# A change to a kernel

A Trainium2 kernel in raw Bass. Each change is traced through the code before it is run; then its result is given, and at the end why.

## The inputs

From the reference program:

~~~python
kernel_name = 'mk_xattn_ffn_d1_seqx_r4_0aba3b'
~~~

The reference program's inputs, by name, type and shape:

~~~text
x: float32 [32, 128, 256]
ctx_1024: float32 [32, 128, 256]
L0_xattn_Wq: float32 [256, 256]
L0_xattn_bq: float32 [256]
L0_xattn_Wk: float32 [256, 256]
L0_xattn_bk: float32 [256]
L0_xattn_Wv: float32 [256, 256]
L0_xattn_bv: float32 [256]
L0_xattn_Wd: float32 [256, 256]
L0_xattn_bd: float32 [256]
L0_ffn_w_red: float32 [256, 16]
L0_ffn_wg: float32 [8, 16]
L0_ffn_W1: float32 [8, 256, 512]
L0_ffn_b1: float32 [8, 512]
L0_ffn_W2: float32 [8, 512, 256]
L0_ffn_b2: float32 [8, 256]
~~~

## The kernel

This version passes the check below. Parts that the changes do not touch are left out, as marked.

~~~python
import concourse.bass as bass
from concourse import mybir
from contextlib import ExitStack
P = 128
C = 256
NH = 16
HD = C // NH
NT = 32
NTOK = NT * P
NE = 8
HID = 512
NG = 16
KC = C // P
KH = HID // P
# ... lines 15 to 29 stand in the diff
R1 = 20
NH1 = R1 // 2
S1 = (R1 * P - NE * (P - 1)) // P + 1
S2 = NS - S1
# ... lines 34 to 36 left out
LAST = NT + 6
FIRST = NT - 1
HOLD = NT - CR
# ... lines 40 to 58 stand in the diff
    return 0 <= s < NS
def build(nc, x, ctx_in, Wq, bq, Wk, bk, Wv, bv, Wd, bd, w_red, wg, W1, b1, W2, b2, out):
    f32, bf16, i32 = mybir.dt.float32, mybir.dt.bfloat16, mybir.dt.int32
    ALU, ACT, AX = mybir.AluOpType, mybir.ActivationFunctionType, mybir.AxisListType.X
    qkv_scr = nc.dram_tensor("qkv_scr", [NT, P, NH, W3], f32, kind="Internal").ap()
    row_scr = nc.dram_tensor("row_scr", [NTOK, ROW], f32, kind="Internal").ap()
    es = ExitStack()
    with es:
        def sb(name, shape, dt=f32):
            return es.enter_context(nc.sbuf_tensor(name, shape, dt))
        S = {n: es.enter_context(nc.semaphore(n)) for n in SEMS}
        w1b = sb("w1b", [P, NE, W1W])
# ... lines 71 to 74 left out
        wT = wA[:, :].rearrange("p (a n) -> p a n", a=KC)
        wD = sb("wD", [P, KC, EXT])
        gate = wT[:, :, 3 * C:3 * C + NE]
        bqkv = sb("bqkv", [P, 3, C])
        bdb = sb("bdb", [P, EXT])
        bdc = sb("bdc", [P, KC])
        ones = sb("ones", [P, P], bf16)
        ident = sb("ident", [P, P])
        mask = sb("mask", [P, NB])
        half = sb("half", [P, 1])
        half8 = sb("half8", [P, NE])
# ... lines 86 to 93 left out
        pid = sb("pid", [P, 1])
        seg = sb("seg", [P, NE, NT])
        seg_a = sb("seg_a", [P, NE, R1])
# ... lines 97 to 104 stand in the diff
        pad = sb("pad", [P, 3, 4 * C])
        kx = sb("kx", [P, 2, NH * P])
        ax = sb("ax", [P, NH * P])
        a2 = [sb(f"a2{k}", [P, C]) for k in range(2)]
        mx = sb("mx", [P, NH])
        sm = sb("sm", [P, NH])
        rsm = sb("rsm", [P, NH])
        oT = sb("oT", [P, KC, P])
# ... lines 113 to 123 stand in the diff
        gsc = sb("gsc", [P, CR, NE])
        def bank(name):
            return es.enter_context(nc.psum_tensor(name, [P, 512], f32))
        bT, bQ, bKV, bO, bY, bA, bL, bX = (bank(n) for n in ("bT", "bQ", "bKV", "bO", "bY", "bA", "bL", "bX"))
# ... lines 128 to 133 left out
        wst = [x0[:, 2048 + 512 * w:2560 + 512 * w].rearrange("p (a c) -> p a c", a=KC) for w in range(4)]
        wrp, wrT = (b2b[:, k * C:(k + 1) * C].rearrange("p (a c) -> p a c", a=KC) for k in range(2))
        wrc = b2b[:, 4 * C:5 * C].rearrange("p (a c) -> p a c", a=KC)
        bdm = b2b[:, 5 * C:6 * C].rearrange("p (a c) -> p a c", a=KC)
        wgT = sb("wgT", [NG, NE])
        wsum = sb("wsum", [NG, 1])
        wgb, wgs = (b2b[:, 2 * C + k * P:2 * C + (k + 1) * P] for k in range(2))
# ... lines 141 to 147 stand in the diff
        ids = sb("ids", [P, NSP], i32)
        texp = sb("texp", [P, NSP], i32)
        ohe = oh[:, :, :].rearrange("p n e -> p e n")
        ohe_a = oh[:, 0:R1, :].rearrange("p n e -> p e n")
        def early(o, *shape):
            t = r0[:, o:o + (shape[0] if len(shape) == 1 else shape[0] * shape[1])]
# ... lines 154 to 168 left out
        selr = [x0[:, 1152 * k:1152 * (k + 1)].bitcast(bf16).rearrange("p (r n) -> p r n", n=SELR)[:, :, 0:NH2]
                for k in range(2)]
        selk = [x0[:, 2304 + 720 * k:3024 + 720 * k].bitcast(bf16)[:, 0:3 * S2P * NH2]
# ... lines 172 to 179 left out
        ig = [sb(f"ig{k}", [P, 1], i32) for k in range(RB)]
        isc = [sb(f"isc{k}", [P, 1], i32) for k in range(YR)]
        gr = [r0[:, k * ROW:(k + 1) * ROW] for k in range(RB)]
        yo = [r0[:, RB * ROW + k * C:RB * ROW + (k + 1) * C] for k in range(YR)]
# ... lines 184 to 189 stand in the diff
        bH = [bKV, bL]
        def spread_heads(in_):
            return in_.unsqueeze(2).broadcast_to((P, NH, NB, HD))
        def block(t):
# ... lines 194 to 204 stand in the diff
            eng.dma_start(wst[3], Wd.rearrange("(a p) c -> p a c", p=P)).then_inc(S["ld_w3"], 16)
            eng.dma_start(bdb[:, 0:C], bd.rearrange("(o n) -> o n", o=1).broadcast_to((P, C))).then_inc(S["ld_bd"], 16)
            eng.dma_start(b1s[:, :], b1.rearrange("e (k p) -> (e k) p", p=P)).then_inc(S["ld_b1"], 16)
        def expert(eng, m, lo, hi):
            n = m % NE
            if m < NE:
                eng.dma_start(w1b[:, n, lo * HID:hi * HID].rearrange("p (k h) -> p k h", h=HID),
                              W1[n].rearrange("(k p) h -> p k h", p=P)[:, lo:hi, :]).then_inc(S["ld_moe"], 16)
            else:
                lo, hi = 2 * lo, 2 * hi
# ... lines 215 to 239 stand in the diff
                if live(a):
                    eng.wait_ge(S[f"st_q{a % 2}"], (a // 2 + 1) * 16)
                    if a > 1:
                        eng.wait_ge(S["kx"], a - 1)
                        eng.wait_ge(S["pad"], a - 1)
# ... lines 245 to 250 left out
                if 0 <= m < B2_PARTS:
                    if m == 0:
                        eng.wait_ge(S["gxs"], 1)
                    h = NE * C // B2_PARTS
                    eng.dma_start(b2b[:, m * h:(m + 1) * h], b2.rearrange("e c -> (e c)").rearrange("(o n) -> o n", o=1)
                                  [:, m * h:(m + 1) * h].broadcast_to((P, h))).then_inc(S["ld_b2"], 16)
# ... lines 257 to 264 stand in the diff
            eng.memset(ve[:, :], 1.0).then_inc(S["filled"], 1)
            eng.wait_ge(S["filled"], 1)
            eng.affine_select(out=ident[:, :], in_=ident[:, :], compare_op=ALU.not_equal, fill=1.0,
                              base=0, pattern=[[-1, P]], channel_multiplier=1).then_inc(S["ident"], 1)
            eng.memset(wrp, 0.0).then_inc(S["pad0"], 1)
            eng.memset(half8[:, :], -0.5)
        def pool_constants(eng):
            eng.iota(io_r1[:, :], [[1, P]], base=0, channel_multiplier=0, allow_small_or_imprecise_dtypes=True)
            eng.iota(io_k1[:, :], [[P, NSP]], base=0, channel_multiplier=0,
                     allow_small_or_imprecise_dtypes=True).then_inc(S["iotas"], 1)
            eng.memset(pad[:, :, :], 0.0).then_inc(S["zeroed"], 1)
# ... lines 276 to 292 left out
        def pool_norm(eng):
            eng.wait_ge(S["filled"], 2)
            eng.wait_ge(S["nmax"], 1)
# ... lines 296 to 329 stand in the diff
                        done, count = PIECES[t - ROUTE - 1]
                        eng.wait_ge(S[done], count)
                    eng.tensor_tensor(block(kx[:, z % 2, :]), spread_heads(ql[z % 2][:, :, 0:HD]), mask_b,
                                      ALU.mult).then_inc(S["kx"], 1)
                if live(v):
# ... lines 335 to 347 stand in the diff
                    eng.wait_ge(S[f"st_r{k}"], len(range(k, R1, CR)) * 16)
            if a == S1:
                eng.wait_ge(S["idg"], 1)
                eng.wait_ge(S["ids"], 1)
                for k in range(CR):
                    eng.wait_ge(S[f"st_r{k}"], len(range(k, NT, CR)) * 16)
            if slotted(a):
                k = a % RB
# ... lines 356 to 382 stand in the diff
        def weight_copy(eng, k, w):
            eng.wait_ge(S["wtr"], k + 1)
            dst = wD[:, :, 0:C] if w == 3 else wT[:, :, (2, 0, 1)[w] * C:((2, 0, 1)[w] + 1) * C]
# ... lines 386 to 392 stand in the diff
            eng.tensor_reduce(nr2[:, :], wgs.rearrange("p (e g) -> p e g", e=NE), AX,
                              ALU.add).then_inc(S["nr2"], 1)
            eng.wait_ge(S["nr2"], 1)
            eng.tensor_scalar(nrm[:, :], nr2[:, :], 1e-8, None, ALU.max).then_inc(S["nmax"], 1)
            eng.wait_ge(S["wrt"], 1)
            eng.tensor_reduce(wsum[:, :], bY[0:NG, 0:C], AX, ALU.add, negate=True).then_inc(S["ctr0"], 1)
# ... lines 399 to 404 stand in the diff
            eng.tensor_tensor(gate, bY[:, C:C + KC * NE].rearrange("p (a e) -> p a e", a=KC),
                              nri[:, :].unsqueeze(1).broadcast_to((P, KC, NE)), ALU.mult).then_inc(S["gate"], 1)
            eng.wait_ge(S["ident"], 1)
            eng.tensor_reduce(mask[:, :], ident[:, :].rearrange("p (x b) -> p b x", b=NB), AX,
                              ALU.add).then_inc(S["mask"], 1)
        def expand(eng, s1):
            eng.wait_ge(S["tr_a"], s1 + 1)
            if s1 > 0:
# ... lines 413 to 423 stand in the diff
                    eng.wait_ge(S["mx"], s0 + 1)
                    eng.tensor_tensor(lg, lg, mx[:, :].unsqueeze(2).broadcast_to((P, NH, NH)),
                                      ALU.subtract).then_inc(S["lsub"], 1)
                if live(w):
                    eng.wait_ge(S["wd"], w + 1)
# ... lines 429 to 474 stand in the diff
                    eng.wait_ge(S["sm"], s0 + 1)
                    eng.reciprocal(rsm[:, :], sm[:, :]).then_inc(S["rsm"], 1)
                    if s0 > 1:
                        eng.wait_ge(S["tr_a"], s0 - 1)
                    eng.wait_ge(S["rsm"], s0 + 1)
# ... lines 480 to 495 left out
        def heads(t, k):
            return t.rearrange("p (j d) -> p d j" if k == 0 else "p (j d) -> p j d", d=HD)
# ... lines 498 to 612 left out
                eng.tensor_scalar(texp[:, S1:NS], tsum, float(NE - 1), None, ALU.min).then_inc(S["texp"], 1)
# ... lines 614 to 619 left out
                eng.tensor_tensor(ids[:, S1:NS], emp, inv, ALU.add).then_inc(S["ids"], 1)
# ... lines 621 to 636 left out
                eng.tensor_copy(gT[n % 2][:, :, :], bT[:, 0:C].rearrange("p (a c) -> p a c", a=KC)).then_inc(S["gT"], 1)
        def vector_down(eng, s):
# ... lines 639 to 641 left out
            if slotted(b):
                k = b % YR
                eb = eng.value_load(texp[0:1, b:b + 1], min_val=0, max_val=NE - 1)
                eng.reciprocal(rsc[b % 2], gr[b % RB][:, SC:SC + 1]).then_inc(S["rsc"], 1)
                eng.wait_ge(S["down"], b + 1)
                eng.tensor_tensor(yb[b % 2], bQ[:, 0:C], b2b[:, bass.ds(eb * C, C)], ALU.add).then_inc(S["yb"], 1)
                eng.wait_ge(S["yb"], b + 1)
# ... lines 649 to 655 stand in the diff
                eng.wait_ge(S["rs"], k + (0, 7)[w])
            eng.activation(junk[:, :], in_, ACT.Identity, scale=-1.0 / C,
                           accum_out=nm[:, w:w + 1]).then_inc(S[f"nm{w}"], 1)
            eng.wait_ge(S[f"nm{w}"], k + 1)
# ... lines 660 to 675 stand in the diff
                          .broadcast_to((P, NE * NG))).then_inc(S["ld_g"], 16)
            with nc.allow_non_contiguous_dma("wg transposed and bd by columns, 384 elements"):
                eng.dma_start(wgT[:, :], wg.rearrange("e g -> g e")).then_inc(S["ld_g"], 16)
                eng.dma_start(bdc[:, :], bd.rearrange("(a p) -> p a", p=P)).then_inc(S["ld_bc"], 16)
            eng.wait_ge(S["filled"], 2)
# ... lines 681 to 710 stand in the diff
                    if z > 2:
                        eng.wait_ge(S["pvo"], z - 2)
                    eng.activation(pad[:, z % 3, :].rearrange("p (w l i) -> p w l i", w=2, l=NH)[:, :, :, 0:HD],
                                   ql[z % 2][:, :, HD:].rearrange("p l (w i) -> p w l i", w=2),
                                   ACT.Copy).then_inc(S["pad"], 1)
                if live(s0):
                    eng.wait_ge(S["lsub"], s0 + 1)
                    if s0 > 0:
                        eng.wait_ge(S["norm"], s0)
                    eng.activation(pr, bL[:, 0:C], ACT.Exp, scale=HD ** -0.5).then_inc(S["exp"], 1)
                if t == NT + 2:
                    for s in SLOTS_AT[NT + 1]:
# ... lines 723 to 739 stand in the diff
                        eng.wait_ge(S["wd"], s1)
                    eng.activation(oT[:, :, :].rearrange("p m (i b) -> p m i b", i=NH),
# ... lines 742 to 747 stand in the diff
            for d in range(HOLD, NT):
# ... lines 749 to 754 stand in the diff
                eng.wait_ge(S["up"], a + 1)
                if a > 1:
                    eng.wait_ge(S["down"], a - 1)
                for k in range(KH):
                    i_ = eng.activation(hT[a % 2][:, k, :], bH[a % 2][:, k * P:(k + 1) * P], ACT.Gelu,
                                        bias=w1s[a % 2][:, KC * HID + k:KC * HID + k + 1])
                i_.then_inc(S["gel"], 1)
        def fill(eng, n, bank_=bX):
# ... lines 763 to 769 stand in the diff
                                       wst[w][:, a, c * P:(c + 1) * P], ident[:, :])
            i_.then_inc(S["wtr"], 1)
        def tensor_setup(eng):
# ... lines 773 to 816 stand in the diff
                    for r in range(4):
                        l = 8 * m + 2 * r + s
                        i_ = eng.matmul(out_[32 * r:32 * (r + 1), m * P:(m + 1) * P],
                                        stat[:, 32 * l - 16 * s:32 * l - 16 * s + 32],
                                        moving[:, l * P:(l + 1) * P], start=(s == 0), stop=(s == 1))
            return i_
# ... lines 823 to 830 stand in the diff
                    eng.wait_ge(S["kx"], s0 + 1)
                    eng.wait_ge(S["pad"], s0 + 1)
                    if s0 > 0:
                        eng.wait_ge(S["exp"], s0)
                    blocks(eng, bL, pad[:, s0 % 3, 0:2 * C], kx[:, s0 % 2, :]).then_inc(S["qk"], 1)
                if t == ROUTE + 2:
                    eng.wait_ge(S["cnt_r"], 1)
                if live(w):
                    if w > 0:
                        eng.wait_ge(S["x2"], w)
                    else:
                        eng.wait_ge(S["gxs"], 1)
                        eng.wait_ge(S["wT"], 4)
                    eng.wait_ge(S["oT"], w + 1)
                    for k in range(KC):
                        i_ = eng.matmul(bY[:, 0:EXT], oT[:, k, :], wD[:, k, :], start=(k == 0), stop=(k == KC - 1))
# ... lines 847 to 870 stand in the diff
                    eng.wait_ge(S["x2"], w + 1)
                    tensor_counts_a(eng)
                if t == ROUTE + 7:
                    tensor_inverse_a(eng)
                if live(s1):
                    if s1 > 0:
                        eng.wait_ge(S["oT"], s1)
# ... lines 878 to 883 left out
                    tensor_rows(eng, s)
                if t < 4:
# ... lines 886 to 891 stand in the diff
                eng.wait_ge(S["ax"], s1)
            if t == ROUTE + 8:
                eng.wait_ge(S["idg_a"], 1)
            for k in range(KC):
                i_ = eng.transpose(bA[:, k * P:(k + 1) * P], a2[s1 % 2][:, k * P:(k + 1) * P], ident[:, :])
            i_.then_inc(S["tr_a"], 1)
        def tensor_gate(eng):
            eng.wait_ge(S["bdm"], 1)
            eng.wait_ge(S["ld_b1"], 16)
            eng.wait_ge(S["ld_w3"], 16)
            for k in range(KC):
                eng.matmul(bY[:, 304:304 + NE], bdm[:, k, :], gate[:, k, :], start=(k == 0), stop=(k == KC - 1))
            for c in range(KC):
                for k in range(KC):
                    eng.matmul(bY[:, 320 + c * NE:320 + (c + 1) * NE], wst[3][:, k, c * P:(c + 1) * P], gate[:, k, :],
                               start=(k == 0), stop=(k == KC - 1))
            eng.transpose(bY[:, 352:352 + NE * KH], b1s[:, :], ident[0:NE * KH, 0:NE * KH]).then_inc(S["gx"], 1)
# ... lines 909 to 913 left out
        def tensor_inverse_a(eng):
            for n in range(R1):
# ... lines 916 to 918 left out
                i_ = eng.matmul(bA[:, C:C + 2 * S1], selr_a[k][:, :, n % NH1],
# ... lines 920 to 928 left out
        def tensor_inverse(eng):
            eng.wait_ge(S["oT"], NT)
            for n in range(NT):
# ... lines 932 to 934 left out
                i_ = eng.matmul(bO[:, 0:3 * S2P], selr[k][:, :, n % NH2],
# ... lines 936 to 938 left out
        def tensor_up(eng, s):
            a = s - 2
            if slotted(a):
# ... lines 942 to 949 left out
                for k in range(KH):
                    for c in range(KC):
                        i_ = eng.matmul(bH[a % 2][:, k * P:(k + 1) * P],
                                        w1s[a % 2][:, c * HID + k * P:c * HID + (k + 1) * P],
                                        gT[a % 2][:, c, :], start=(c == 0), stop=(c == KC - 1))
                i_.then_inc(S["up"], 1)
# ... lines 956 to 969 stand in the diff
            if b == 0:
                eng.wait_ge(S["texp_a"], 1)
                eng.wait_ge(S["ld_moe"], MOE)
            if b == S1:
                eng.wait_ge(S["texp"], 1)
            if slotted(b):
# ... lines 976 to 981 left out
                for k in range(KH):
                    i_ = eng.matmul(bQ[:, 0:C], hT[b % 2][:, k, :],
# ... lines 984 to 986 left out
        rv_a, rv = [0], [0]
# ... lines 988 to 1007 left out
                vector_down(eng, s)
        @engines.scalar
# ... lines 1010 to 1015 stand in the diff
            tensor_setup(eng)
            tensor_attention(eng)
# ... lines 1018 to 1040 left out
~~~

## The check

Each version is built for the chip and then run in the instruction-level simulator with its race detector on. The run must end, and the outputs must be finite and agree with the reference within bounds. A version can fail by a data race, a semaphore race, a deadlock, NaN or inf, wrong values, a read of memory that it has not written, or a refusal by the build. The simulator fills memory that was never written with NaN and refuses most reads of bytes that still belong to an earlier tile.

## Change 1, to the kernel above

~~~diff
--- before.py
+++ after.py
@@ -15,15 +15,18 @@
 NS = NT + NE - 1
 NSP = NS + 1
 EXT = C + NE
-SC = 2 * C + NE
-ROW = SC + 1
+SC = EXT
+RS = EXT + 1
+NB_ = EXT + 2
+ROW = EXT + 3
 EPS = 1e-5
 W1W = KC * HID + KH
 NB = P // NH
 W3 = 3 * HD
-XR = 10
+XR = 12
+CT = 6
 CR = 5
-RB = 5
+RB = 6
 YR = 4
 LAGSB = 4
 NH2 = NT // 2
@@ -40,19 +43,19 @@
 ROUTE = R1 + 4
 SLOTS_AT = {t: (t - FIRST,) for t in range(FIRST, LAST + 1)}
 NEXT = LAST + 1 - FIRST
-EARLY_IN = 3
-HALVES_IN = 3
+EARLY_IN = 2
+HALVES_IN = 1
 MOE = 16 * (EARLY_IN + 2 * (2 * NE - EARLY_IN))
 B2_IN = HALVES_IN + 2 * (2 * NE - EARLY_IN)
 B2_PARTS = 4
 SELR = NH2 + 2
 PIECES = (("oh_a", 1), ("rv_a", 5), ("rv_a", 10), ("rv_a", 13), ("texp_a", 1), ("selk_a", 1), ("taken_a", 1))
-SEMS = ("ld_x0 ld_x1 ld_c0 ld_c1 st_q0 st_q1 ld_q0 ld_q1 st_r0 st_r1 st_r2 st_r3 st_r4 ld_w0 ld_w1 ld_w2 ld_w3 ld_g ld_b ld_bd "
+SEMS = ("ld_x0 ld_x1 ld_x2 ld_c0 ld_c1 ld_c2 st_q0 st_q1 ld_q0 ld_q1 st_r0 st_r1 st_r2 st_r3 st_r4 ld_w0 ld_w1 ld_w2 ld_w3 ld_g ld_b ld_bd "
         "ld_b1 ld_bc ld_moe ld_b2 pad0 filled ident iotas const zeroed mask nmax gpow wrt ctr0 ctr bdm gmm gate gx gxs "
-        "wtr wT gsq nr2 wide xn tr_in tr_c xT cT qq kv kvad qad xb kx pad qk mx lsub exp sm rsm norm tr_a ax pvo oT wd x2 x2n gm gsub "
-        "scaled score nm0 nm1 va0 va1 ve0 ve1 pw rs oh cnt rv selr selp selk invmm texp idg ids ig isc yo yb "
+        "wtr wT wqs wqc gsq nr2 wide tr_in xT qq kv kvad qad xb kx pad qk mx lsub exp sm rsm norm tr_a ax pvo oT wd x2 nb gm gsub "
+        "scaled score nm0 nm1 va0 va1 ve0 ve1 pw rs rsd oh cnt rv selr selp selk invmm texp idg ids ig isc yo yb "
         "oh_a cnt_a cnt_r rv_a selr_a selp_a selk_a invmm_a texp_a idg_a taken_a "
-        "gat0 gat1 gat2 gat3 gat4 sca0 sca1 sca2 sca3 w1s gT rsc up gtr gel down").split()
+        "gat0 gat1 gat2 gat3 gat4 gat5 xg sca0 sca1 sca2 sca3 w1s gT rsc up gtr gel down").split()
 def live(t):
     return 0 <= t < NT
 def slotted(s):
@@ -97,8 +100,8 @@
         one8 = sb("one8", [P, NE])
         taken = sb("taken", [P, NE])
         xt = sb("xt", [P, XR, EXT])
-        ct = sb("ct", [P, 4, C])
-        xn = sb("xn", [P, C])
+        ct = sb("ct", [P, CT, C])
+        qsum = sb("qsum", [P, KC])
         xcT = sb("xcT", [P, 4, P])
         qkv = [sb(f"qkv{k}", [P, NH, W3]) for k in range(2)]
         ql = [sb(f"ql{k}", [P, NH, W3]) for k in range(2)]
@@ -113,11 +116,10 @@
         cat = [sb(f"cat{k}", [P, ROW]) for k in range(CR)]
         junk = sb("junk", [P, C])
         nm, va = (sb(n, [P, 2]) for n in ("nm", "va"))
-        ve = sb("ve", [P, 3])
-        rs = [sb(f"rs{k}", [P, 3]) for k in range(3)]
-        nb = [sb(f"nb{k}", [P, 2]) for k in range(3)]
+        ve = sb("ve", [P, 2])
+        rs = [sb(f"rs{k}", [P, 2]) for k in range(3)]
         eps2 = sb("eps2", [P, 2])
-        half3 = sb("half3", [P, 3])
+        half2 = sb("half2", [P, 2])
         gm = sb("gm", [P, 1])
         ge = sb("ge", [P, NE])
         glog = sb("glog", [P, NT, NE])
@@ -141,7 +143,7 @@
         nr2, nrm, nri = (sb(n, [P, NE]) for n in ("nr2", "nrm", "nri"))
         warm = sb("warm", [P, 2])
         b1s = sb("b1s", [NE * KH, P])
-        r0 = sb("r0", [P, RB * ROW + (YR + 1) * C])[:, :]
+        r0 = sb("r0", [P, 3800])[:, :]
         r1 = sb("r1", [P, 2 * W1W + C])[:, :]
         oh = sb("oh", [P, NT, NE], bf16)
         idg = sb("idg", [P, NSP], i32)
@@ -184,6 +186,7 @@
         w1s = [r1[:, k * W1W:(k + 1) * W1W] for k in range(2)]
         hT = [wA[:, k * HID:(k + 1) * HID].rearrange("p (k c) -> p k c", k=KH) for k in range(2)]
         gT = [wA[:, 2 * HID + k * C:2 * HID + (k + 1) * C].rearrange("p (a c) -> p a c", a=KC) for k in range(2)]
+        xg = [r0[:, RB * ROW + (YR + 1 + k) * C:RB * ROW + (YR + 2 + k) * C] for k in range(2)]
         yb = [r0[:, RB * ROW + YR * C:RB * ROW + (YR + 1) * C], r1[:, 2 * W1W:2 * W1W + C]]
         held = sb("held", [P, 2])
         rsc = [sb(f"rsc{k}", [P, 1])[:, :] for k in range(2)]
@@ -194,11 +197,8 @@
             return t.rearrange("p (l b i) -> p l b i", l=NH, b=NB)
         mask_b = mask[:, :].unsqueeze(1).unsqueeze(3).broadcast_to((P, NH, NB, HD))
         def sync_setup(eng):
-            eng.dma_start(xt[:, 0:2, 0:C], x[0:2].rearrange("n p c -> p n c")).then_inc(S["ld_x0"], 16)
-            for w, src in ((1, Wk), (2, Wv)):
+            for w, src in ((1, Wk), (2, Wv), (0, Wq)):
                 eng.dma_start(wst[w], src.rearrange("(a p) c -> p a c", p=P)).then_inc(S[f"ld_w{w}"], 16)
-            eng.dma_start(ct[:, 0:2, :], ctx_in[0:2].rearrange("n p c -> p n c")).then_inc(S["ld_c0"], 16)
-            eng.dma_start(wst[0], Wq.rearrange("(a p) c -> p a c", p=P)).then_inc(S["ld_w0"], 16)
             for k, src in enumerate((bk, bv, bq)):
                 eng.dma_start(bqkv[:, k, :], src.rearrange("(o n) -> o n", o=1).broadcast_to((P, C))
                               ).then_inc(S["ld_b"], 16)
@@ -215,25 +215,26 @@
                 eng.dma_start(w2[:, (n * KH + lo) * C:(n * KH + hi) * C].rearrange("p (k c) -> p k c", c=C),
                               W2[n].rearrange("(k p) c -> p k c", p=P)[:, lo:hi, :]).then_inc(S["ld_moe"], 16)
         def sync_attention(eng):
-            for t in range(-1, LAST + 1):
+            for t in range(-3, LAST + 1):
                 a, g = t, t - 7
                 if live(a):
                     eng.wait_ge(S["qad"], a + 1)
                     eng.dma_start(qkv_scr[a], qkv[a % 2][:, :, :]).then_inc(S[f"st_q{a % 2}"], 16)
                 if live(g):
-                    eng.wait_ge(S["x2n"], g + 1)
+                    eng.wait_ge(S["nb"], g + 1)
+                    eng.wait_ge(S["rsd"], g + 1)
                     eng.wait_ge(S["score"], g + 1)
                     eng.dma_start(row_scr[g * P:(g + 1) * P, :], cat[g % CR][:, :]).then_inc(S[f"st_r{g % CR}"], 16)
-                n = t + 3
+                n = t + 5
                 if live(n) and n % 2 == 0:
                     if n >= XR:
                         eng.wait_ge(S["x2"], n - XR + 2)
+                    if n >= CT:
+                        eng.wait_ge(S["tr_in"], n - CT + 2)
                     eng.dma_start(xt[:, n % XR:n % XR + 2, 0:C], x[n:n + 2].rearrange("n p c -> p n c")
-                                  ).then_inc(S[f"ld_x{n // 2 % 2}"], 16)
-                    if n >= 4:
-                        eng.wait_ge(S["tr_c"], n - 2)
-                    eng.dma_start(ct[:, n % 4:n % 4 + 2, :], ctx_in[n:n + 2].rearrange("n p c -> p n c")
-                                  ).then_inc(S[f"ld_c{n // 2 % 2}"], 16)
+                                  ).then_inc(S[f"ld_x{n // 2 % 3}"], 16)
+                    eng.dma_start(ct[:, n % CT:n % CT + 2, :], ctx_in[n:n + 2].rearrange("n p c -> p n c")
+                                  ).then_inc(S[f"ld_c{n // 2 % 3}"], 16)
                 if t == -1:
                     for m in range(EARLY_IN):
                         expert(eng, m, 0, KC)
@@ -257,8 +258,7 @@
         def pool_setup(eng):
             eng.memset(ident[:, :], 0.0).then_inc(S["filled"], 1)
             eng.memset(half[:, :], -0.5)
-            eng.memset(half3[:, 0:2], -0.5)
-            eng.memset(half3[:, 2:3], 0.5)
+            eng.memset(half2[:, :], -0.5)
             eng.memset(eps2[:, :], EPS)
             eng.memset(nm[:, :], 0.0)
             eng.memset(va[:, :], 0.0)
@@ -296,34 +296,34 @@
             eng.tensor_tensor(nri[:, :], nrm[:, :], half8[:, :], ALU.pow).then_inc(S["gpow"], 1)
         def pool_attention(eng):
             for t in range(-1, LAST + 1):
-                n, v, d, z = t + 1, t - 1, t - 6, t - 2
+                n, v, d, z = t + 1, t - 2, t - 6, t - 2
                 if live(n) or live(d):
                     if live(n):
                         eng.wait_ge(S["ve0"], n + 1)
                         if n > 2:
-                            eng.wait_ge(S["xn"], n - 2)
                             eng.wait_ge(S["qad"], n - 2)
                     if live(d):
                         eng.wait_ge(S["ve1"], d + 1)
                         if d > 2:
-                            eng.wait_ge(S["x2n"], d - 2)
+                            eng.wait_ge(S["nb"], d - 2)
                             if d - 3 < HOLD:
                                 eng.wait_ge(S["score"], d - 2)
                             else:
                                 eng.wait_ge(S["scaled"], d - 2 - HOLD)
-                    eng.tensor_tensor(rs[t % 3][:, :], ve[:, :], half3[:, :], ALU.pow).then_inc(S["pw"], 1)
-                    eng.wait_ge(S["pw"], t + 2)
-                    eng.tensor_tensor(nb[t % 3][:, :], nm[:, :], rs[t % 3][:, 0:2], ALU.mult).then_inc(S["rs"], 1)
+                    eng.tensor_tensor(rs[t % 3][:, :], ve[:, :], half2[:, :], ALU.pow).then_inc(S["rs"], 1)
+                if live(d):
+                    eng.wait_ge(S["rs"], t + 2)
+                    eng.tensor_copy(cat[d % CR][:, RS:RS + 1], rs[t % 3][:, 1:2]).then_inc(S["rsd"], 1)
                 if t == -1:
                     pool_norm(eng)
-                if t == 0:
+                if t == 1:
                     pool_constants(eng)
                 if live(z):
                     eng.wait_ge(S["mask"], 1)
                     eng.wait_ge(S[f"ld_q{z % 2}"], (z // 2 + 1) * 16)
                     if z > 1:
                         eng.wait_ge(S["qk"], z - 1)
-                    else:
+                    if z == 1:
                         eng.wait_ge(S["wT"], 4)
                         eng.wait_ge(S["gx"], 1)
                     if 0 <= t - ROUTE - 1 < len(PIECES):
@@ -335,13 +335,26 @@
                     if v == 0:
                         eng.wait_ge(S["ld_bd"], 16)
                         eng.wait_ge(S["gxs"], 1)
-                    eng.wait_ge(S["xn"], v + 1)
                     eng.wait_ge(S["qad"], v + 1)
                     eng.tensor_tensor(xt[:, v % XR, :], xt[:, v % XR, :], bdb[:, :], ALU.add).then_inc(S["xb"], 1)
                 for s in SLOTS_AT.get(t, ()):
                     pool_ffn(eng, s)
         def pool_ffn(eng, s):
-            a, c = s, s - 4
+            c = s - 4
+            for a in (0, 1) if s == 0 else (s + 1,):
+                pool_gather(eng, a)
+            if slotted(c):
+                k = c % YR
+                if c >= YR:
+                    eng.wait_ge(S[f"sca{k}"], c // YR * 16)
+                eng.tensor_copy(isc[k][:, :], (idg if c < S1 else ids)[:, c:c + 1]).then_inc(S["isc"], 1)
+                eng.wait_ge(S["isc"], c + 1)
+                eng.wait_ge(S["yo"], c + 1)
+                eng.tensor_tensor(held[:, 1:2], half[:, :], half[:, :], ALU.add)
+                eng.indirect_dma_start(out, bass.IndirectOffsetOnAxis(ap=isc[k][:, :], axis=0),
+                                       yo[k], None, bounds_check=NTOK - 1,
+                                       oob_is_err=False).then_inc(S[f"sca{k}"], 16)
+        def pool_gather(eng, a):
             if a == 0:
                 eng.wait_ge(S["idg_a"], 1)
                 for k in range(CR):
@@ -356,27 +369,13 @@
                 if a >= RB:
                     eng.wait_ge(S[f"gat{k}"], a // RB * 16)
                 eng.tensor_copy(ig[k][:, :], idg[:, a:a + 1]).then_inc(S["ig"], 1)
-            if slotted(c):
-                k = c % YR
-                if c >= YR:
-                    eng.wait_ge(S[f"sca{k}"], c // YR * 16)
-                eng.tensor_copy(isc[k][:, :], (idg if c < S1 else ids)[:, c:c + 1]).then_inc(S["isc"], 1)
-            if slotted(a):
-                k = a % RB
                 eng.wait_ge(S["ig"], a + 1)
                 if a >= RB:
                     eng.wait_ge(S["yo"], a + 1 - RB)
                 eng.tensor_tensor(held[:, 0:1], half[:, :], half[:, :], ALU.add)
-                eng.indirect_dma_start(gr[k], None, row_scr[0:R1 * P] if a < S1 else row_scr, bass.IndirectOffsetOnAxis(ap=ig[k][:, :], axis=0)
+                eng.indirect_dma_start(gr[k], None, row_scr[0:R1 * P] if a < S1 else row_scr,
+                                       bass.IndirectOffsetOnAxis(ap=ig[k][:, :], axis=0)
                                        ).then_inc(S[f"gat{k}"], 16)
-            if slotted(c):
-                k = c % YR
-                eng.wait_ge(S["isc"], c + 1)
-                eng.wait_ge(S["yo"], c + 1)
-                eng.tensor_tensor(held[:, 1:2], half[:, :], half[:, :], ALU.add)
-                eng.indirect_dma_start(out, bass.IndirectOffsetOnAxis(ap=isc[k][:, :], axis=0),
-                                       yo[k], None, bounds_check=NTOK - 1,
-                                       oob_is_err=False).then_inc(S[f"sca{k}"], 16)
         def pool_end(eng):
             for k in range(YR):
                 eng.wait_ge(S[f"sca{k}"], len(range(k, NS, YR)) * 16)
@@ -386,7 +385,6 @@
             eng.tensor_copy(dst, wbank[w][:, :].rearrange("p (a c) -> p a c", a=KC)).then_inc(S["wT"], 1)
         def vector_setup(eng):
             weight_copy(eng, 0, 1)
-            weight_copy(eng, 1, 2)
             eng.wait_ge(S["ld_g"], 48)
             eng.tensor_tensor(wgs, wgb, wgb, ALU.mult).then_inc(S["gsq"], 1)
             eng.wait_ge(S["gsq"], 1)
@@ -399,6 +397,12 @@
             eng.wait_ge(S["ctr0"], 1)
             eng.scalar_tensor_tensor(wrc[0:NG, :, :].rearrange("p a c -> p (a c)"), wsum[:, :].broadcast_to((NG, C)),
                                      1.0 / C, bY[0:NG, 0:C], ALU.mult, ALU.add).then_inc(S["ctr"], 1)
+            weight_copy(eng, 1, 2)
+            eng.wait_ge(S["ld_w0"], 16)
+            eng.tensor_reduce(qsum[:, :], wst[0], AX, ALU.add, negate=True).then_inc(S["wqs"], 1)
+            eng.wait_ge(S["wqs"], 1)
+            eng.scalar_tensor_tensor(wst[0], qsum[:, :].unsqueeze(2).broadcast_to((P, KC, C)), 1.0 / C, wst[0],
+                                     ALU.mult, ALU.add).then_inc(S["wqc"], 1)
             weight_copy(eng, 2, 0)
             eng.wait_ge(S["gpow"], 1)
             eng.wait_ge(S["gmm"], 1)
@@ -413,11 +417,43 @@
                 eng.wait_ge(S["pvo"], s1)
             eng.tensor_tensor(block(ax[:, :]), spread_heads(bA[:, 0:C].rearrange("p (l i) -> p l i", l=NH)),
                               mask_b, ALU.mult).then_inc(S["ax"], 1)
+        def vector_kv(eng, a):
+            eng.wait_ge(S["kv"], a + 1)
+            if a == 0:
+                eng.wait_ge(S["ld_b"], 48)
+            if a > 1:
+                eng.wait_ge(S[f"st_q{a % 2}"], a // 2 * 16)
+            for k in range(2):
+                i_ = eng.tensor_tensor(qkv[a % 2][:, :, 2 * k * HD:(2 * k + 1) * HD], heads(bKV[:, k * C:(k + 1) * C], k),
+                                       heads(bqkv[:, k, :], k), ALU.add)
+            i_.then_inc(S["kvad"], 1)
+        def vector_q(eng, a):
+            eng.wait_ge(S["qq"], a + 1)
+            eng.wait_ge(S["rs"], a + 1)
+            eng.scalar_tensor_tensor(qkv[a % 2][:, :, HD:2 * HD], heads(bQ[:, 0:C], 0), rs[(a - 1) % 3][:, 0:1],
+                                     heads(bqkv[:, 2, :], 0), ALU.mult, ALU.add)
+            if a >= XR:
+                eng.wait_ge(S["x2"], a - XR + 1)
+            eng.tensor_copy(xt[:, a % XR, C:EXT], bQ[:, C:EXT]).then_inc(S["qad"], 1)
         def vector_attention(eng):
             for t in range(LAST + 1):
                 a, s0, s1, w = t, t - 3, t - 4, t - 5
                 if live(s1) and not live(a):
                     expand(eng, s1)
+                if t < 4:
+                    vector_kv(eng, a)
+                    vector_q(eng, a)
+                if a == 0:
+                    eng.wait_ge(S["ld_bc"], 16)
+                    eng.tensor_copy(bdm, bdc[:, :].unsqueeze(2).broadcast_to((P, KC, P))).then_inc(S["bdm"], 1)
+                if a == 1:
+                    eng.wait_ge(S["gx"], 1)
+                    eng.wait_ge(S["ld_bd"], 16)
+                    eng.tensor_copy(bdb[:, C:EXT], bY[:, 304:304 + NE])
+                    eng.tensor_copy(wD[:, :, C:EXT], bY[:, 320:320 + KC * NE].rearrange("p (a e) -> p a e", a=KC))
+                    eng.tensor_copy(w1b[:, :, KC * HID:], bY[:, 352:352 + NE * KH]
+                                    .rearrange("p (e k) -> p e k", e=NE)).then_inc(S["gxs"], 1)
+                    weight_copy(eng, 3, 3)
                 if live(s0):
                     eng.wait_ge(S["qk"], s0 + 1)
                     eng.tensor_reduce(mx[:, :], lg, AX, ALU.max).then_inc(S["mx"], 1)
@@ -429,46 +465,21 @@
                     eng.wait_ge(S["xb"], w + 1)
                     if w >= CR:
                         eng.wait_ge(S[f"st_r{w % CR}"], w // CR * 16)
-                    eng.tensor_tensor(cat[w % CR][:, C:C + EXT], bY[:, 0:EXT], xt[:, w % XR, :],
+                    eng.tensor_tensor(cat[w % CR][:, 0:EXT], bY[:, 0:EXT], xt[:, w % XR, :],
                                       ALU.add).then_inc(S["x2"], 1)
                     eng.wait_ge(S["x2"], w + 1)
                     if w > 0:
                         eng.wait_ge(S["gsub"], w)
-                    eng.tensor_reduce(gm[:, :], cat[w % CR][:, 2 * C:2 * C + NE], AX, ALU.max,
+                    eng.tensor_reduce(gm[:, :], cat[w % CR][:, C:EXT], AX, ALU.max,
                                       negate=True).then_inc(S["gm"], 1)
                 if live(s1) and live(a):
                     expand(eng, s1)
-                if live(a):
-                    eng.wait_ge(S["kv"], a + 1)
-                    if a == 0:
-                        eng.wait_ge(S["ld_b"], 48)
-                    if a > 1:
-                        eng.wait_ge(S[f"st_q{a % 2}"], a // 2 * 16)
-                    for k in range(2):
-                        i_ = eng.tensor_tensor(qkv[a % 2][:, :, 2 * k * HD:(2 * k + 1) * HD], heads(bKV[:, k * C:(k + 1) * C], k),
-                                               heads(bqkv[:, k, :], k), ALU.add)
-                    i_.then_inc(S["kvad"], 1)
-                if a == 0:
-                    eng.wait_ge(S["ld_bc"], 16)
-                    eng.tensor_copy(bdm, bdc[:, :].unsqueeze(2).broadcast_to((P, KC, P))).then_inc(S["bdm"], 1)
+                if live(a) and t >= 4:
+                    vector_kv(eng, a)
                 if ROUTE <= t < ROUTE + 7:
                     vector_early(eng, t - ROUTE)
-                if live(a):
-                    eng.wait_ge(S["qq"], a + 1)
-                    eng.tensor_tensor(qkv[a % 2][:, :, HD:2 * HD], heads(bQ[:, 0:C], 0), heads(bqkv[:, 2, :], 0), ALU.add)
-                    eng.wait_ge(S["rs"], a + 1)
-                    if a >= XR:
-                        eng.wait_ge(S["x2"], a - XR + 1)
-                    eng.tensor_scalar(xt[:, a % XR, C:EXT], bQ[:, C:EXT], rs[(a - 1) % 3][:, 2:3], None,
-                                      ALU.mult).then_inc(S["qad"], 1)
-                if a == 0:
-                    eng.wait_ge(S["gx"], 1)
-                    eng.wait_ge(S["ld_bd"], 16)
-                    eng.tensor_copy(bdb[:, C:EXT], bY[:, 304:304 + NE])
-                    eng.tensor_copy(wD[:, :, C:EXT], bY[:, 320:320 + KC * NE].rearrange("p (a e) -> p a e", a=KC))
-                    eng.tensor_copy(w1b[:, :, KC * HID:], bY[:, 352:352 + NE * KH]
-                                    .rearrange("p (e k) -> p e k", e=NE)).then_inc(S["gxs"], 1)
-                    weight_copy(eng, 3, 3)
+                if live(a) and t >= 4:
+                    vector_q(eng, a)
                 if live(s0):
                     eng.wait_ge(S["exp"], s0 + 1)
                     eng.tensor_reduce(sm[:, :], pr.rearrange("p (g j) -> p g j", g=NH), AX, ALU.add).then_inc(S["sm"], 1)
@@ -649,7 +660,7 @@
                 if b >= YR:
                     eng.wait_ge(S[f"sca{k}"], b // YR * 16)
                 eng.wait_ge(S["rsc"], b + 1)
-                eng.scalar_tensor_tensor(yo[k], yb[b % 2], rsc[b % 2], gr[b % RB][:, C:2 * C],
+                eng.scalar_tensor_tensor(yo[k], yb[b % 2], rsc[b % 2], gr[b % RB][:, 0:C],
                                          ALU.mult, ALU.add).then_inc(S["yo"], 1)
         def moments(eng, k, w, in_):
             if k + (0, 7)[w] > 0:
@@ -660,16 +671,25 @@
             eng.activation(junk[:, :], in_, ACT.Square, bias=nm[:, w:w + 1],
                            accum_out=va[:, w:w + 1]).then_inc(S[f"va{w}"], 1)
             eng.wait_ge(S[f"va{w}"], k + 1)
-            n = 2 - w
-            eng.activation(ve[:, w:w + 2 * n - 1:2], va[:, w:w + 1].broadcast_to((P, n)), ACT.Identity,
+            eng.activation(ve[:, w:w + 1], va[:, w:w + 1], ACT.Identity,
                            bias=eps2[:, w:w + 1], scale=1.0 / C).then_inc(S[f"ve{w}"], 1)
-        def scalar_context(eng, a):
-            eng.wait_ge(S["tr_c"], a + 1)
+        def scalar_turned(eng, a):
+            eng.wait_ge(S["tr_in"], a + 1)
             if a > 0:
                 eng.wait_ge(S["kv"], a)
-            eng.activation(xcT[:, KC:2 * KC, :], bT[:, C:2 * C].rearrange("p (a c) -> p a c", a=KC),
-                           ACT.Copy).then_inc(S["cT"], 1)
+                eng.wait_ge(S["qq"], a)
+            eng.activation(xcT[:, :, :], bT[:, :].rearrange("p (a c) -> p a c", a=2 * KC),
+                           ACT.Copy).then_inc(S["xT"], 1)
+        def scalar_ahead(eng, t):
+            n = t + 2
+            if live(n):
+                eng.wait_ge(S[f"ld_x{n // 2 % 3}"], (n // 6 + 1) * 16)
+                moments(eng, n, 0, xt[:, n % XR, 0:C])
+            if live(t + 1):
+                scalar_turned(eng, t + 1)
         def scalar_attention(eng):
+            eng.dma_start(ct[:, 0:2, :], ctx_in[0:2].rearrange("n p c -> p n c")).then_inc(S["ld_c0"], 16)
+            eng.dma_start(xt[:, 0:2, 0:C], x[0:2].rearrange("n p c -> p n c")).then_inc(S["ld_x0"], 16)
             eng.wait_ge(S["pad0"], 1)
             eng.dma_start(wrp[:, :, 0:NG], w_red.rearrange("(a p) g -> p a g", p=P)).then_inc(S["ld_g"], 16)
             eng.dma_start(wgb, wg.rearrange("e g -> (e g)").rearrange("(o n) -> o n", o=1)
@@ -681,30 +701,25 @@
             eng.activation(warm[:, 0:1], half[:, :], ACT.Exp)
             for t in range(-2, LAST + 1):
                 a, z, s0, s1, w, d = t, t - 2, t - 3, t - 4, t - 5, t - 6
-                if live(a):
-                    eng.wait_ge(S["tr_in"], a + 1)
-                    if a > 0:
-                        eng.wait_ge(S["qq"], a)
-                    eng.activation(xcT[:, 0:KC, :], bT[:, 0:C].rearrange("p (a c) -> p a c", a=KC),
-                                   ACT.Copy).then_inc(S["xT"], 1)
-                if live(a + 1) or live(d):
+                if t == -2:
+                    scalar_ahead(eng, t)
+                if t == -1:
+                    scalar_turned(eng, 0)
+                    moments(eng, 1, 0, xt[:, 1, 0:C])
+                if live(d):
                     eng.wait_ge(S["rs"], t + 2)
-                r, b = rs[t % 3], nb[t % 3]
-                if live(d):
-                    eng.activation(cat[d % CR][:, 0:C], cat[d % CR][:, C:2 * C], ACT.Identity, bias=b[:, 1:2],
-                                   scale=r[:, 1:2]).then_inc(S["x2n"], 1)
+                    r = rs[t % 3][:, 1:2]
+                    eng.wait_ge(S["nm1"], d + 1)
+                    eng.activation(cat[d % CR][:, NB_:NB_ + 1], nm[:, 1:2], ACT.Copy, scale=r).then_inc(S["nb"], 1)
                     eng.wait_ge(S["gsub"], d + 1)
                     if d < HOLD:
-                        eng.activation(ge[:, :], glog[:, d, :], ACT.Exp, scale=r[:, 1:2],
+                        eng.activation(ge[:, :], glog[:, d, :], ACT.Exp, scale=r,
                                        accum_out=cat[d % CR][:, SC:SC + 1]).then_inc(S["score"], 1)
                     else:
                         eng.activation(gsc[:, d - HOLD, :], glog[:, d, :], ACT.Copy,
-                                       scale=r[:, 1:2]).then_inc(S["scaled"], 1)
-                if live(a + 1):
-                    if a + 1 > 0:
-                        eng.wait_ge(S["tr_in"], a + 1)
-                    eng.activation(xn[:, :], xt[:, (a + 1) % XR, 0:C], ACT.Identity, bias=b[:, 0:1],
-                                   scale=r[:, 0:1]).then_inc(S["xn"], 1)
+                                       scale=r).then_inc(S["scaled"], 1)
+                if 0 <= t < 5:
+                    scalar_ahead(eng, t)
                 if live(z):
                     eng.wait_ge(S["zeroed"], 1)
                     eng.wait_ge(S[f"ld_q{z % 2}"], (z // 2 + 1) * 16)
@@ -723,17 +738,11 @@
                         scalar_ffn(eng, s)
                 if live(w):
                     eng.wait_ge(S["gm"], w + 1)
-                    eng.activation(glog[:, w, :], cat[w % CR][:, 2 * C:2 * C + NE], ACT.Identity,
+                    eng.activation(glog[:, w, :], cat[w % CR][:, C:EXT], ACT.Identity,
                                    bias=gm[:, :]).then_inc(S["gsub"], 1)
-                    moments(eng, w, 1, cat[w % CR][:, C:2 * C])
-                n = a + 2
-                if t == -1:
-                    scalar_context(eng, 0)
-                if live(n):
-                    eng.wait_ge(S[f"ld_x{n // 2 % 2}"], (n // 4 + 1) * 16)
-                    moments(eng, n, 0, xt[:, n % XR, 0:C])
-                if live(a + 1) and t >= 0:
-                    scalar_context(eng, a + 1)
+                    moments(eng, w, 1, cat[w % CR][:, 0:C])
+                if t >= 5:
+                    scalar_ahead(eng, t)
                 if live(s1):
                     eng.wait_ge(S["pvo"], s1 + 1)
                     if s1 > 0:
@@ -742,6 +751,7 @@
                                    bO[:, 0:C].rearrange("p (m b i) -> p m i b", m=KC, i=NH),
                                    ACT.Copy).then_inc(S["oT"], 1)
                 for s in SLOTS_AT.get(t, ()):
+                    scalar_rows(eng, s)
                     if t != NT + 1:
                         scalar_ffn(eng, s)
             eng.wait_ge(S["scaled"], CR)
@@ -749,6 +759,15 @@
                 eng.activation(ge[:, :], gsc[:, d - HOLD, :], ACT.Exp,
                                accum_out=cat[d % CR][:, SC:SC + 1]).then_inc(S["score"], 1)
                 eng.wait_ge(S["score"], d + 1)
+        def scalar_rows(eng, s):
+            n = s - 1
+            if slotted(n):
+                k = n % RB
+                eng.wait_ge(S[f"gat{k}"], (n // RB + 1) * 16)
+                if n > 1:
+                    eng.wait_ge(S["gtr"], n - 1)
+                eng.activation(xg[n % 2], gr[k][:, 0:C], ACT.Identity, bias=gr[k][:, NB_:NB_ + 1],
+                               scale=gr[k][:, RS:RS + 1]).then_inc(S["xg"], 1)
         def scalar_ffn(eng, s):
             a = s - 2
             if slotted(a):
@@ -763,7 +782,7 @@
             for _ in range(n):
                 eng.transpose(bank_[:, 0:P], ident[:, :], ident[:, :])
         def weight_transposes(eng, w):
-            eng.wait_ge(S[f"ld_w{w}"], 16)
+            eng.wait_ge(*((S["wqc"], 1) if w == 0 else (S[f"ld_w{w}"], 16)))
             for a in range(KC):
                 for c in range(KC):
                     i_ = eng.transpose(wbank[w][:, c * C + a * P:c * C + (a + 1) * P],
@@ -773,44 +792,39 @@
             eng.wait_ge(S["ident"], 1)
             fill(eng, 12)
             weight_transposes(eng, 1)
-            weight_transposes(eng, 2)
-            tensor_context(eng, 0)
-            fill(eng, 4)
-            tensor_x(eng, 0)
-            tensor_kv(eng, 0)
-            weight_transposes(eng, 0)
             eng.wait_ge(S["pad0"], 1)
             eng.wait_ge(S["ld_g"], 48)
             for k in range(KC):
                 i_ = eng.transpose(bY[:, k * P:(k + 1) * P], wrp[:, k, :], ident[:, :])
             i_.then_inc(S["wrt"], 1)
-            fill(eng, 6)
+            weight_transposes(eng, 2)
+            tensor_turned(eng, 0)
             eng.wait_ge(S["ctr"], 1)
             for k in range(KC):
                 i_ = eng.matmul(bY[:, C + k * NE:C + (k + 1) * NE], wrc[0:NG, k, :], wgT[:, :], start=True, stop=True)
             i_.then_inc(S["gmm"], 1)
-        def tensor_x(eng, a):
-            eng.wait_ge(S["cT"], a + 1)
-            eng.wait_ge(S["xn"], a + 1)
+            weight_transposes(eng, 0)
+            fill(eng, 4)
+        def tensor_turned(eng, a):
+            eng.wait_ge(S[f"ld_x{a // 2 % 3}"], (a // 6 + 1) * 16)
+            eng.wait_ge(S[f"ld_c{a // 2 % 3}"], (a // 6 + 1) * 16)
+            if a > 0:
+                eng.wait_ge(S["xT"], a)
             for k in range(KC):
-                i_ = eng.transpose(bT[:, k * P:(k + 1) * P], xn[:, k * P:(k + 1) * P], ident[:, :])
+                eng.transpose(bT[:, k * P:(k + 1) * P], xt[:, a % XR, k * P:(k + 1) * P], ident[:, :])
+            for k in range(KC):
+                i_ = eng.transpose(bT[:, (KC + k) * P:(KC + k + 1) * P], ct[:, a % CT, k * P:(k + 1) * P],
+                                   ident[:, :])
             i_.then_inc(S["tr_in"], 1)
         def tensor_kv(eng, a):
             if a > 0:
                 eng.wait_ge(S["kvad"], a)
             else:
                 eng.wait_ge(S["wT"], 2)
+            eng.wait_ge(S["xT"], a + 1)
             for k in range(KC):
                 i_ = eng.matmul(bKV[:, :], xcT[:, KC + k, :], wT[:, k, 0:2 * C], start=(k == 0), stop=(k == KC - 1))
             i_.then_inc(S["kv"], 1)
-        def tensor_context(eng, a):
-            eng.wait_ge(S[f"ld_c{a // 2 % 2}"], (a // 4 + 1) * 16)
-            if a > 0:
-                eng.wait_ge(S["xT"], a)
-            for k in range(KC):
-                i_ = eng.transpose(bT[:, (KC + k) * P:(KC + k + 1) * P], ct[:, a % 4, k * P:(k + 1) * P],
-                                   ident[:, :])
-            i_.then_inc(S["tr_c"], 1)
         def blocks(eng, out_, stat, moving):
             for m in range(KC):
                 for s in range(2):
@@ -823,8 +837,8 @@
         def tensor_attention(eng):
             for t in range(LAST + 1):
                 a, s0, s1, w = t, t - 3, t - 4, t - 5
-                if live(a) and a > 0:
-                    tensor_x(eng, a)
+                if t < 5:
+                    tensor_project(eng, a)
                 if live(s1) and not live(a):
                     tensor_turn(eng, t, s1)
                 if live(s0):
@@ -847,24 +861,8 @@
                     i_.then_inc(S["wd"], 1)
                 if live(s1) and live(a):
                     tensor_turn(eng, t, s1)
-                if live(a):
-                    if a > 0:
-                        tensor_kv(eng, a)
-                    if a > 0:
-                        eng.wait_ge(S["qad"], a)
-                    else:
-                        eng.wait_ge(S["gate"], 1)
-                        eng.wait_ge(S["wT"], 3)
-                    eng.wait_ge(S["xT"], a + 1)
-                    for k in range(KC):
-                        i_ = eng.matmul(bQ[:, 0:EXT], xcT[:, k, :], wT[:, k, 2 * C:3 * C + NE], start=(k == 0),
-                                        stop=(k == KC - 1))
-                    i_.then_inc(S["qq"], 1)
-                if a == 0:
-                    tensor_gate(eng)
-                    weight_transposes(eng, 3)
-                if live(a + 1):
-                    tensor_context(eng, a + 1)
+                if live(a) and t >= 5:
+                    tensor_project(eng, a)
                 if live(s1):
                     eng.wait_ge(S["ax"], s1 + 1)
                 if t == ROUTE + 1:
@@ -886,6 +884,22 @@
                     fill(eng, 10, bA)
                 if t == NT + 5:
                     tensor_counts(eng)
+        def tensor_project(eng, a):
+            tensor_kv(eng, a)
+            if a > 0:
+                eng.wait_ge(S["qad"], a)
+            else:
+                eng.wait_ge(S["gate"], 1)
+                eng.wait_ge(S["wT"], 3)
+            for k in range(KC):
+                i_ = eng.matmul(bQ[:, 0:EXT], xcT[:, k, :], wT[:, k, 2 * C:3 * C + NE], start=(k == 0),
+                                stop=(k == KC - 1))
+            i_.then_inc(S["qq"], 1)
+            if live(a + 1):
+                tensor_turned(eng, a + 1)
+            if a == 1:
+                tensor_gate(eng)
+                weight_transposes(eng, 3)
         def tensor_turn(eng, t, s1):
             eng.wait_ge(S["norm"], s1 + 1)
             if s1 > 0:
@@ -956,14 +970,13 @@
         def tensor_rows(eng, s):
             n = s - 1
             if slotted(n):
-                eng.wait_ge(S[f"gat{n % RB}"], (n // RB + 1) * 16)
+                eng.wait_ge(S["xg"], n + 1)
                 if n > 0:
                     eng.wait_ge(S["gT"], n)
                 else:
                     eng.wait_ge(S["xT"], NT)
-                    eng.wait_ge(S["cT"], NT)
                 for k in range(KC):
-                    i_ = eng.transpose(bT[:, k * P:(k + 1) * P], gr[n % RB][:, k * P:(k + 1) * P], ident[:, :])
+                    i_ = eng.transpose(bT[:, k * P:(k + 1) * P], xg[n % 2][:, k * P:(k + 1) * P], ident[:, :])
                 i_.then_inc(S["gtr"], 1)
         def tensor_down(eng, s):
             b = s - 3
@@ -1010,6 +1023,7 @@
         def _(eng):
             scalar_attention(eng)
             for s in range(NEXT, NS + LAGSB):
+                scalar_rows(eng, s)
                 scalar_ffn(eng, s)
         @engines.tensor
         def _(eng):
~~~

### Trace

1. Hunks in order.
- Constants: `ROW` 521 to 267, `SC`=264, `RS`=265, `NB_`=266; `XR` 12, `CT` 6, `RB` 6; `EARLY_IN` 2, `HALVES_IN` 1; semaphores `ld_x2 ld_c2 wqs wqc nb rsd gat5 xg` in, `xn tr_c cT x2n` out.
- Buffers: `ct`, `qsum`, `ve`/`rs` two columns, `half2`, `r0` 3800, `xg`.
- Queues: first x and context loads move to scalar; sync starts at t=-3 and loads n=t+5.
- Pool: `rs`, new `rsd`, constants at t=1, `wT`/`gx` wait only for z=1, `xb` at v=t-2, gathers one slot earlier.
- Vector: Wq centred in place, `vector_kv`, `vector_q`, gate copy at a=1, `cat` columns.
- Scalar: `scalar_turned`, `scalar_ahead`, `nb`, `scalar_rows`.
- Tensor: `tensor_turned` fills all of `bT`; `tensor_project`; rows come from `xg`.

2. Space and layout. `xt` grows 2112 B and `ct` 2048 B per partition; `xn` frees 1024, `cat` 5·254·4=5080, `r0` 340. The net is smaller. In `r0`, gathers end at 6·267=1602, `yo` at 2626, `yb[0]` at 2882, `xg` at 3394, inside 3800. The extents of `early` are left out; 3800 exceeds the printed need.

3. Load counts. Whole and half experts: 2+2·14=30, so `MOE`=480. `B2_IN` is 1+28=29, where it was 3+26=29. The unseen half-expert lines use a start that agrees with both forms.

4. Is `row_scr` fully written? Columns 0:264 come from `x2`, 264 from `score`, 265 from `rsd`, 266 from `nb`. Sync waits for `nb`, `rsd` and `score`; `score` follows `x2` through `gm` and `gsub`. Closed. Slot reuse: `x2` of w waits for `st_r` of w-5, and `rsd` of d follows `ve1` of d, which follows that `x2`.

5. Arithmetic. Centring Wq over its input axis makes x@Wqc equal (x-mean)@Wq. `vector_q` multiplies by `rs[(a-1)%3][:, 0:1]` and adds the bias. The gate weights are already centred by `wsum`, so the unscaled copy of `bQ[:, C:EXT]` equals the old product with the deviation. `nb` is `nm`·r with `nm` the negative mean, so `xg`=x·r-mean·r. Values agree. Each new Vector instruction has at most one PSUM tensor input; the Scalar ones take [P,1] SBUF scale and bias. Legal.

6. Loads and semaphores. n=6 (t=1) waits for `tr_in` 2, so tiles 0 and 1 have left `ct`. n=8 waits for `tr_in` 4, which follows `xT` 3; scalar turned tile 2 after `moments` of tile 3, so both waits on `ld_x1`≥16 have passed before its second increment. n=12 in `xt` waits for `x2` 2 at slots 0 and 1. The last, n=30, waits for `x2` 20 and `tr_in` 26. Two in-flight DMAs never share one semaphore. Closed.

7. `rs` counts. Pool increments once for t=-1..37, so the count after t is t+2. `vector_q` of a needs a+1, written at t=a-1, index (a-1)%3. Scalar at t needs t+2, index t%3. Can `ve` change under the pow? The write for tile n+1 waits for `rs`≥n+1=t+2, and column 1 for d+1 waits for d+8=t+2. Reuse after three trips waits for `qad` n-2, `nb` d-2 and `score` or `scaled`. At t=31 there is no `qad` wait, but `ve1` 26 follows `gm` from vector t=30, behind `vector_q` of 29. Closed.

8. `nm[:, 1:2]` is read by `nb` and later rewritten by `moments` of w=d+1, both on ScalarE, whose queue is strict FIFO; the rewrite also waits for `rs`. The read itself waits for `nm1` d+1. Closed.

9. Prologue cycle? Tensor: transposes of 1, `wrt`, transposes of 2, `tensor_turned(0)`, wait `ctr`, `gmm`, then `wqc` and transposes of 0. Vector: copy 1, norms, `ctr0`, `ctr`, copy 2 (wtr≥2), `wqs`, `wqc`, copy 0 (wtr≥3), gate. Each wait points backwards. Pool at t=-1 needs `ve0` 1 from scalar t=-2, then `nmax`. Scalar t=-1 needs `tr_in` 1, then `rs` 1. Scalar t=0 needs `rs` 2 and `tr_in` 2; the latter follows `qq` 1, which needs `gate`, not scalar t=0.

10. Trips 1, 2, 4, 5. Gate: tensor a=1 waits for `bdm` from vector t=0; vector a=1 then copies and raises `gxs`; pool t=2 waits for it for `xb` of 0. At t=4 tensor projects first, needing `kvad` 4 and `xT` 5 from t=3; scalar turns tile 5 before exp. At t=5 both move to the late place: project(5) needs `kvad` 5 and `xT` 6 from t=4, and scalar turns tile 6 afterwards. `moments(0,1)` needs `rs` 7 from pool t=5, which needs `ve0` 7 from scalar t=4. No cycle.

11. `kx(0)` no longer waits for `wT` 4. Does bank or buffer reuse need it? `wbank` and the definition of `x0` are left out. Any bank of `wbank[3]` used at t=3 is covered: project(3) waits for `kvad` 3 from vector t=2, behind `weight_copy(eng, 3, 3)` at t=1. The wait kept at z=1 fits `kx[1]` overlaying `wst` at 2048:4096, while z=0 uses 0:2048. Nothing printed puts `kx(0)` over `wst`.

12. `bT` and `xcT`: writing `bT` waits for `xT` a; writing `xcT` waits for `kv` a and `qq` a; both projections follow `xT` a+1. In-place `xb` of v: `qad` v+1 implies the transposes (through `qq`) and the moments (through `rs`) are done. Closed.

13. FFN start. s=0 gathers 0 and 1 after `idg_a` and `st_r` of rows 0..19, columns 0:534 of `r0`, close to the old first gather's 0:521. Gather a waits for `yo` a-5, so tile a-6 has been consumed, its `xg` included. `xg[n%2]` waits for `gtr` n-1. Tensor row 0 waits for `xg` 1 and `xT` 32.

14. Does the late score block this? Sync stops at t=34 on `score` 28, raised after scalar's t=38. Inside its loop scalar needs only gathers 0..6, all below `S1`=13, from rows already stored. Gather 13 moves to s=12, ahead of scatter 8; vector needs scatter 8 only for b=12, later than the row copy of tile 13. The lines producing `idg` are left out, but row copy 13 already depended on them. No cycle.

15. Weighing: no fault follows from the printed lines. The riskiest new access is the raw transposition of `xt` beside the in-place bias add; `qad` v+1 together with `rs` in `vector_q` closes it. The remaining risk lies in unseen aliases (`early`, `wbank`, `x0`). The forecast is a pass.

Verdict before the run: it passes the check (chance of passing: 82 in 100).

### Result

The version failed with a data race.

~~~text
RaceCondition: Single-core race (core 0)
READ(half8) without proper synchronization with prior op WRITE(half8) which is Pool instruction #15, but this READ is only synchronized with Pool instructions through #14.
Prior Instruction I-479 :  PL Memset out=[dt.float32@half8_set:[[8, 128], [1, 8]]] mode=Const constant=3204448256 
Current Instruction I-484 :  PL TensorTensor wait:S[nmax]>=1 out=[dt.float32@nri_set:[[8, 128], [1, 8]]] in=[dt.float32@nrm_set:[[8, 128], [1, 8]], dt.float32@half8_set:[[8, 128], [1, 8]]] op=AluOpType.pow  update:S[gpow]++1
~~~

## Trying a fix

The message sets Pool's memset of `half8` (#15, I-479) against the Pool pow of `pool_norm` (I-484), which writes `nri`. The pow waits for `filled` and `nmax`. `nmax` leads back through `gsq` and `ld_g` to ScalarE's wait for `pad0`, raised by the `wrp` memset, the instruction just before `half8`'s: #14. The old `eng.wait_ge(S["pw"], t + 2)` at t=-1 stood on a later Pool instruction and so covered #15; the change deleted it, and its replacement, the `rs` wait, runs only under `live(d)`. A repair must put the memset behind an increment that `nmax` already follows. Moving it ahead of the `wrp` memset does so without a new wait. Later Pool trips are covered: `ve0` of n follows `rs` n, so `pool_constants` at t=1 follows the pow of t=0. No second such read is printed.

~~~diff
--- before.py
+++ after.py
@@ -267,6 +267,6 @@
             eng.affine_select(out=ident[:, :], in_=ident[:, :], compare_op=ALU.not_equal, fill=1.0,
                               base=0, pattern=[[-1, P]], channel_multiplier=1).then_inc(S["ident"], 1)
+            eng.memset(half8[:, :], -0.5)
             eng.memset(wrp, 0.0).then_inc(S["pad0"], 1)
-            eng.memset(half8[:, :], -0.5)
         def pool_constants(eng):
             eng.iota(io_r1[:, :], [[1, P]], base=0, channel_multiplier=0, allow_small_or_imprecise_dtypes=True)
~~~

With the two memsets exchanged, `half8` becomes #14 and the instruction that raises `pad0` #15, so the chain `pad0`, `ld_g`, `gsq`, `nr2`, `nmax` covers both. No count, size or wait changes, and no cycle can arise, since the moved memset waits for nothing. The fault came very early in the run, so it may have hidden another one, most likely in an alias that rests on a left-out line, such as `wbank` or `early`. That is the main risk. Chance of passing: 80 in 100.

The patched version failed with a data race.

~~~text
RaceCondition: Single-core race (core 0)
WRITE(nm) without proper synchronization with prior op READ(nm) which is Activation instruction #52, but this WRITE is only synchronized with Activation instructions through #51.
Prior Instruction I-4447 : ACT Activation wait:S[nm1]>=1 out=[dt.float32@cat0_set+266:[[267, 128], [1, 1]]] in=[dt.float32@nm_set+1:[[2, 128], [1, 1]], 0, dt.float32@rs0_set+1:[[2, 128], [1, 1]], 0] func=ActivationFunctionType.Copy  update:S[nb]++1
Current Instruction I-4460 : ACT Activation wait:S[rs]>=8 out=[dt.float32@junk_set:[[256, 128], [1, 256]], dt.float32@nm_set+1:[[2, 128], [1, 1]]] in=[dt.float32@cat1_set:[[267, 128], [1, 256]], 0, -0.00390625, 0] func=ActivationFunctionType.Identity  update:S[nm1]++1
~~~

### A second try, on top of the first

The first fault is gone: the run got past `half8`, and another race that it hid now shows. At t=6 ScalarE reads `nm[:, 1:2]` for `nb` of d=0 (I-4447, ACT #52, output `cat0_set+266`). Later in the trip `moments` of w=1 (I-4460, input `cat1_set`) rewrites that column, having waited for `rs` 8, which does not lead back to #52. The read used to be PoolE's product `nb`, which raised `rs` itself. The change moved it to ScalarE, where nothing waits for it; step 8 took queue order as enough. The repair waits for `nb` before the rewrite. Tile w-1 is d of the same trip, so the count is w. Waiting before `moments` holds back only this rewrite. PoolE's read of `rs` needs nothing: the next trip's `rs` wait covers it.

~~~diff
--- before.py
+++ after.py
@@ -741,4 +741,6 @@
                     eng.activation(glog[:, w, :], cat[w % CR][:, C:EXT], ACT.Identity,
                                    bias=gm[:, :]).then_inc(S["gsub"], 1)
+                    if w > 0:
+                        eng.wait_ge(S["nb"], w)
                     moments(eng, w, 1, cat[w % CR][:, 0:C])
                 if t >= 5:
~~~

`nb` reaches w in the same trip, on the same engine and before the new wait, because d equals w-1; for w=0 nothing was read. The count is always reached and no cycle arises. Other ScalarE rewrites hold: `junk` and `va` behind `nm0`, `nm1`, `va0`, `va1` and `rs`, `ge` behind `gsub`, `scaled` and `score`, `xg` behind `gtr`. The routing and expert phases have probably not been reached yet, so an alias in a left-out line can still break the run. Chance of passing: 75 in 100.

The patched version passed the check.

The run of the first try showed that the exchanged memsets cure the `half8` race; the last adds the `nb` wait and passes. Both give real order and keep the change. The patched version was not run on a chip.

"where nothing waits for it" is false: sync waits for `nb` g+1, Pool for `nb` d-2. "holds back only this rewrite" is false: later ScalarE work queues behind it. "A repair must put the memset behind an increment that `nmax` already follows" is too strict: a wait for `rs` 1 before the pow of `pool_norm` would also order it, since Pool raises that count after the memset.

## Why change 1 failed

The deciding rule is in the messages: between these Pool accesses, and between these ScalarE accesses, program order alone does not count for this check. A wait or an explicit drain must cover the earlier access; a wait for an increment of a later compute instruction of that engine does so too, as the exchanged memsets show. Before the change the first was covered by Pool's wait for `pw`, the second by an `rs` increment that Pool's own read of `nm` raised. The rule holds for a write after a read too.

On a chip, only the checker likely objects to the first: both operands start at the same partition and have 128 partitions, so each Q7 core reads what it wrote itself; the Trainium skill's GPSIMD engine reference describes the stale read for partitions that a different core wrote. No chip run shows this.

The trace in hindsight. No step visited `half8`. Step 7 recounted `rs` but never asked what else the removed `wait_ge(S["pw"], t + 2)` ordered. Step 9 followed Pool at t=-1 through `ve0` and `nmax` for a cycle only and did not list what `pool_norm` reads. Step 15 was therefore false in saying that no fault follows from the printed lines.

Step 8 also closed wrongly for this check, as the run of the first try showed. It rested on ScalarE's strict FIFO and on a wait for `rs`, an increment that Pool makes without waiting for the `nb` activation of that trip. The patched version waits for `nb` itself.

Step 6 said that in-flight DMAs never share a semaphore. That is too wide: `ld_b` and `ld_g` each take three loads, but their consumers wait for the full 48.

To carry over. When a change removes an engine's wait on its own semaphore, or moves a read to another engine, list every earlier write and read on that engine which that order covered, constants included, and find for each later access that conflicts with one of them another wait that covers it. In this check the queue order of Pool or ScalarE alone does not replace that wait.
